# A change to a kernel

A Trainium2 kernel in Tile for eight cores. Each change is traced through the code before it is run; then its result is given, and at the end why.

## The inputs

From the reference program:

~~~python
kernel_name = 'mk_flamingo_gated_d1_seqx_r8_0825c8'
~~~

The reference program's inputs, by name, type and shape, before any split over the cores:

~~~text
x: bfloat16 [16, 64, 256]
ctx_1024: bfloat16 [16, 64, 128]
g_xattn: bfloat16 [1]
g_ffn: bfloat16 [1]
L0_xattn_Wq: bfloat16 [256, 2048]
L0_xattn_Wk: bfloat16 [128, 2048]
L0_xattn_Wv: bfloat16 [128, 2048]
L0_xattn_Wo: bfloat16 [2048, 256]
L0_xattn_gq: bfloat16 [128]
L0_xattn_gk: bfloat16 [128]
L0_ffn_ln1_w: bfloat16 [256]
L0_ffn_ln2_w: bfloat16 [256]
L0_ffn_wq: bfloat16 [256, 2048]
L0_ffn_wk: bfloat16 [256, 2048]
L0_ffn_wv: bfloat16 [256, 2048]
L0_ffn_wo: bfloat16 [2048, 256]
L0_ffn_gate_w: bfloat16 [16, 256]
L0_ffn_eg_w: bfloat16 [16, 176, 256]
L0_ffn_eu_w: bfloat16 [16, 176, 256]
L0_ffn_ed_w: bfloat16 [16, 256, 176]
L0_ffn_sg_w: bfloat16 [352, 256]
L0_ffn_su_w: bfloat16 [352, 256]
L0_ffn_sd_w: bfloat16 [256, 352]
~~~

## The kernel

This version passes the check below.

~~~python
import numpy as np
import concourse.bass as bass
from concourse import mybir
BF = mybir.dt.bfloat16
F32 = mybir.dt.float32
ACT = mybir.ActivationFunctionType
ALU = mybir.AluOpType
AX = mybir.AxisListType
ET = mybir.EngineType
R8 = ("core_a", "core_b", "hbm")
def input_shard_spec():
    return {
        "x": (R8, None, None),
        "ctx_1024": (R8, None, None),
        "L0_ffn_eg_w": (R8, None, None),
        "L0_ffn_eu_w": (R8, None, None),
        "L0_ffn_ed_w": (R8, None, None),
    }
def kernel(tc, ins, outs):
    nc = tc.nc
    with (
        tc.sbuf_pool(name="w", bufs=1) as W,
        tc.sbuf_pool(name="a", bufs=1) as A,
        tc.sbuf_pool(name="d", bufs=3) as D,
        tc.sbuf_pool(name="m", bufs=4) as M,
        tc.psum_pool(name="pp", bufs=4) as PP,
        tc.psum_pool(name="ps", bufs=2) as PS,
        tc.psum_pool(name="po", bufs=1) as PO,
        tc.psum_pool(name="pt", bufs=1) as PT,
        tc.manual_schedule(engines={ET.PE, ET.SP, ET.Activation, ET.DVE, ET.Pool}),
    ):
        body(tc, nc, ins, outs, W, A, D, M, PP, PS, PO, PT)
def body(tc, nc, ins, outs, W, A, D, M, PP, PS, PO, PT):
    out = outs[0]
    groups = [list(range(8))]
    GR = [(0, 8), (8, 12), (12, 16)]
    nc.scalar.preload_act_table_set("natural_log_exp_and_others")
    ident = A.tile([128, 128], BF, name="ident")
    nc.gpsimd.memset(ident[:], 0.0)
    nc.gpsimd.affine_select(out=ident[:], in_=ident[:], pattern=[[-1, 128]], compare_op=ALU.not_equal,
                            fill=1.0, base=0, channel_multiplier=1)
    ones = A.tile([128, 64], BF, name="ones")
    nc.vector.memset(ones[:], 1.0)
    eps = A.tile([128, 4], F32, name="eps")
    for i, v in enumerate((1e-5, 1e-11, 128e-5, 1e-6)):
        nc.vector.memset(eps[:, i:i + 1], v)
    xt = A.tile([128, 256], BF, name="xt")
    nc.sync.dma_start(out=xt[:], in_=ins["x"].rearrange("b s c -> (b s) c"))
    ctx = A.tile([128, 128], BF, name="ctx")
    nc.sync.dma_start(out=ctx[:], in_=ins["ctx_1024"].rearrange("b s c -> (b s) c"))
    parn = A.tile([6, 128], BF, name="parn")
    nc.gpsimd.dma_start(out=parn[0:1, :], in_=ins["L0_xattn_gq"].rearrange("(o p) -> o p", o=1))
    nc.gpsimd.dma_start(out=parn[1:2, :], in_=ins["L0_xattn_gk"].rearrange("(o p) -> o p", o=1))
    nc.gpsimd.dma_start(out=parn[2:4, :], in_=ins["L0_ffn_ln1_w"].rearrange("(k p) -> k p", p=128))
    nc.gpsimd.dma_start(out=parn[4:6, :], in_=ins["L0_ffn_ln2_w"].rearrange("(k p) -> k p", p=128))
    gg = A.tile([128, 2], F32, name="gg")
    nc.gpsimd.dma_start(out=gg[:, 0:1], in_=ins["g_xattn"].rearrange("(o p) -> o p", o=1).broadcast_to([128, 1]))
    nc.gpsimd.dma_start(out=gg[:, 1:2], in_=ins["g_ffn"].rearrange("(o p) -> o p", o=1).broadcast_to([128, 1]))
    def load_n(name, parts, kk):
        ts = []
        w = 2048 // parts
        v = ins[name].rearrange("(k p) n -> p k n", p=128)
        for i in range(parts):
            t = W.tile([128, kk, w], BF, name=f"{name}_{i}")
            nc.sync.dma_start(out=t[:], in_=v[:, :, i * w:(i + 1) * w])
            ts.append(t)
        return ts
    def load_o(name):
        ts = []
        v = ins[name].rearrange("(h p) n -> p h n", p=128)
        for i in range(2):
            t = W.tile([128, 8, 256], BF, name=f"{name}_{i}")
            nc.sync.dma_start(out=t[:], in_=v[:, i * 8:(i + 1) * 8, :])
            ts.append(t)
        return ts
    Wk = load_n("L0_xattn_Wk", 2, 1)
    Wq = load_n("L0_xattn_Wq", 4, 2)
    Wv = load_n("L0_xattn_Wv", 2, 1)
    Wo = load_o("L0_xattn_Wo")
    egn = W.tile([128, 2, 3, 256], BF, name="egn")
    edn = W.tile([128, 2, 384], BF, name="edn")
    mf = np.where(np.tril(np.ones((64, 64))) > 0, 0.0, -1e9).astype(np.float32)
    mtab = nc.inline_tensor(np.concatenate([mf, mf], 0))
    mask = A.tile([128, 64], BF, name="mask")
    nc.gpsimd.dma_start(out=mask[:], in_=mtab[:, :])
    gate = A.tile([16, 256], BF, name="gate")
    nc.gpsimd.dma_start(out=gate[:], in_=ins["L0_ffn_gate_w"][:, :])
    pid = nc.gpsimd.partition_id()
    for m, (e, s) in enumerate((("L0_ffn_eg_w", "L0_ffn_sg_w"), ("L0_ffn_eu_w", "L0_ffn_su_w"))):
        nc.sync.dma_start(out=egn[:, m, 0:2, :], in_=ins[e][:, 0:128, :].rearrange("e p d -> p e d"))
        nc.gpsimd.dma_start(out=egn[96:128, m, 2, :], in_=ins[s][bass.ds(pid * 32, 32), :])
        for x in range(2):
            nc.sync.dma_start(out=egn[x * 48:(x + 1) * 48, m, 2, :], in_=ins[e][x, 128:176, :])
    edv = ins["L0_ffn_ed_w"].rearrange("e (k p) i -> p e k i", p=128)
    for x in range(2):
        nc.sync.dma_start(out=edn[:, :, x * 128:(x + 1) * 128], in_=edv[:, x, :, 0:128])
        nc.sync.dma_start(out=edn[:, :, 256 + x * 48:256 + (x + 1) * 48], in_=edv[:, x, :, 128:176])
    nc.gpsimd.dma_start(out=edn[:, :, 352:384],
                        in_=ins["L0_ffn_sd_w"][:, bass.ds(pid * 32, 32)].rearrange("(k p) i -> p k i", p=128))
    wq_k = [None] * 4
    for i in range(2):
        for j, nm in enumerate(("L0_ffn_wq", "L0_ffn_wk")):
            t = W.tile([128, 2, 1024], BF, name=f"{nm}{i}")
            last_qk = nc.sync.dma_start(out=t[:], in_=ins[nm].rearrange("(k p) n -> p k n", p=128)[:, :, i * 1024:(i + 1) * 1024])
            wq_k[j * 2 + i] = t
    wq, wk = wq_k[0:2], wq_k[2:4]
    wv = load_n("L0_ffn_wv", 2, 2)
    sgn = W.tile([96, 2, 256], BF, name="sgn")
    nc.sync.dma_start(out=sgn[:, 0, :], in_=ins["L0_ffn_sg_w"][256:352, :])
    nc.sync.dma_start(out=sgn[:, 1, :], in_=ins["L0_ffn_su_w"][256:352, :])
    sdn = W.tile([128, 2, 96], BF, name="sdn")
    nc.sync.dma_start(out=sdn[:], in_=ins["L0_ffn_sd_w"][:, 256:352].rearrange("(k p) i -> p k i", p=128))
    wo = load_o("L0_ffn_wo")
    tg = A.tile([128, 2], F32, name="tg")
    t_e = A.tile([128, 2], F32, name="t_e")
    t_s = A.tile([128, 2], F32, name="t_s")
    def tanh_act():
        nc.scalar.activation(t_e[:], gg[:], ACT.Abs)
        nc.scalar.activation(t_e[:], t_e[:], ACT.Exp, scale=-2.0)
        nc.scalar.activation(t_s[:], gg[:], ACT.Sign)
    def tanh_dve():
        nc.vector.tensor_scalar(out=tg[:], in0=t_e[:], scalar1=1.0, scalar2=None, op0=ALU.add)
        nc.vector.reciprocal(tg[:], tg[:])
        nc.vector.tensor_scalar(out=t_e[:], in0=t_e[:], scalar1=-1.0, scalar2=1.0, op0=ALU.mult, op1=ALU.add)
        nc.vector.tensor_mul(tg[:], tg[:], t_e[:])
        nc.vector.tensor_mul(tg[:], tg[:], t_s[:])
    tpb = PT.tile([128, 2, 512], BF, name="tpb")
    turn = [0]
    def tp_tile(n, w):
        turn[0] ^= 1
        return tpb[:, turn[0], 0:n * w].rearrange("p (n w) -> p n w", n=n)
    def warm(n, rows=128):
        w = PP.tile([128, 512], F32, name="warm", tag="mm")
        for _ in range(n):
            nc.tensor.matmul(w[0:64, :], lhsT=ones[:], rhs=ones[:, 0:1].broadcast_to([128, 512]),
                             start=True, stop=True)
    def copy(eng, out, in_):
        if eng == "a":
            nc.scalar.copy(out, in_)
        else:
            nc.vector.tensor_copy(out, in_)
    def stats(src, key):
        st = A.tile([128, 6], F32, name=f"st{key}")
        mv = A.tile([128, 2], F32, name=f"mv{key}")
        nc.vector.bn_stats(st[:], src)
        nc.vector.bn_aggr(mv[:], st[:])
        return mv
    def rsqrt(src, scale, bias, key, n=1):
        r = A.tile([128, n], F32, name=f"rs{key}")
        nc.scalar.activation(r[:], src, ACT.Ln, scale=scale, bias=bias)
        nc.scalar.activation(r[:], r[:], ACT.Exp, scale=-0.5)
        return r
    def transpose2(src, key, par=None, wcol=0):
        ps = tp_tile(2, 128)
        for k in range(2):
            nc.tensor.transpose(ps[:, k, :], src[:, k * 128:(k + 1) * 128], ident[:])
        dst = A.tile([128, 2, 128], BF, name=f"T{key}")
        if par is None:
            nc.vector.tensor_copy(dst[:], ps)
        else:
            nc.vector.tensor_scalar(out=dst[:, 0, :], in0=ps[:, 0, :], scalar1=par[:, wcol:wcol + 1],
                                    scalar2=None, op0=ALU.mult)
            nc.scalar.activation(dst[:, 1, :], ps[:, 1, :], ACT.Copy, scale=par[:, wcol + 1:wcol + 2])
        return dst
    warm(8)
    mv0 = stats(xt[:], "0")
    rs0 = rsqrt(mv0[:, 1:2], 1.0, eps[:, 0:1], "0")
    h0 = A.tile([128, 256], BF, name="h0")
    nc.vector.tensor_scalar(out=h0[:], in0=xt[:], scalar1=mv0[:, 0:1], scalar2=rs0[:, 0:1],
                            op0=ALU.subtract, op1=ALU.mult)
    ctp = tp_tile(1, 128)
    nc.tensor.transpose(ctp[:, 0, :], ctx[:], ident[:])
    ctxT = A.tile([128, 1, 128], BF, name="ctxT")
    nc.scalar.copy(ctxT[:], ctp)
    h0T = transpose2(h0, "0")
    kT = A.tile([128, 16, 128], BF, name="kT")
    ksq = A.tile([128, 16, 128], BF, name="ksq")
    par = A.tile([128, 6], F32, name="par")
    gqk = A.tile([128, 1], F32, name="gqk")
    for g in range(4):
        ps = PP.tile([128, 4, 128], F32, name="ps", tag="mm")
        for j in range(4):
            h = g * 4 + j
            nc.tensor.matmul(ps[:, j, :], lhsT=Wk[h // 8][:, 0, (h % 8) * 128:(h % 8 + 1) * 128], rhs=ctxT[:, 0, :],
                             start=True, stop=True)
        if g == 0:
            parp = tp_tile(1, 6)
            nc.tensor.transpose(parp[:, 0, :], parn[:], ident[0:6, 0:6])
            nc.vector.tensor_copy(par[:], parp[:, 0, :])
            nc.vector.tensor_mul(gqk[:], par[:, 0:1], par[:, 1:2])
        nc.scalar.activation(ksq[:, g * 4:g * 4 + 4, :], ps[:], ACT.Square)
        nc.vector.tensor_scalar(out=kT[:, g * 4:g * 4 + 4, :], in0=ps[:], scalar1=gqk[:, 0:1], scalar2=None,
                                op0=ALU.mult)
    def proj_T(w, hT, dst, g, eng, sq=None, sqe=None):
        ps = PP.tile([128, 4, 128], F32, name="ps", tag="mm")
        for j in range(4):
            h = g * 4 + j
            per = 16 // len(w)
            for k in range(2):
                nc.tensor.matmul(ps[:, j, :], lhsT=w[h // per][:, k, (h % per) * 128:(h % per + 1) * 128],
                                 rhs=hT[:, k, :], start=(k == 0), stop=(k == 1))
        d = dst[:, g * 4:g * 4 + 4, :]
        copy(eng, d, ps[:])
        if sq is not None:
            sqe.tensor_mul(sq[:, g * 4:g * 4 + 4, :], d, d)
    def proj_V(wsrc, aT, kk, dst, g, engs):
        for b in range(2):
            ps = PP.tile([128, 4, 128], F32, name="ps", tag="mm")
            for k in range(kk):
                for p in range(2):
                    w = wsrc[g][:, k, :].rearrange("p (h t d) -> p t h d", t=2, d=128)[:, p, :, :]
                    nc.tensor.matmul(ps[p * 64:(p + 1) * 64, :, :], lhsT=aT[:, k, b * 64:(b + 1) * 64], rhs=w,
                                     start=(k == 0), stop=(k == kk - 1), skip_group_check=True)
            copy(engs[b], dst[:, b, g * 4:(g + 1) * 4, :], ps[:])
    def scores(qT, kTt, gr, masked):
        h0_, h1_ = gr
        n = h1_ - h0_
        s = PS.tile([128, n, 64], F32, name="s", tag="s")
        if masked:
            for b in range(2):
                nc.tensor.matmul(s[b * 64:(b + 1) * 64, :, :], lhsT=ident[:, b * 64:(b + 1) * 64],
                                 rhs=mask[:].unsqueeze(1).broadcast_to([128, n, 64]), start=True, stop=False,
                                 skip_group_check=True)
        for j in range(n):
            h = h0_ + j
            for b in range(2):
                nc.tensor.matmul(s[b * 64:(b + 1) * 64, j, :], lhsT=qT[:, h, b * 64:(b + 1) * 64],
                                 rhs=kTt[:, h, b * 64:(b + 1) * 64], start=not masked, stop=True,
                                 skip_group_check=True)
        return s
    def p_transpose(P, gr, eng):
        n = (gr[1] - gr[0]) // 2
        pt = tp_tile(n, 128)
        for j in range(n):
            nc.tensor.transpose(pt[:, j, :], P[:, 2 * j:2 * j + 2, :], ident[:])
        pts = D.tile([128, n, 128], BF, name="pts", tag="pts")
        copy(eng, pts[:], pt)
        return pts
    def pv(gr, pts, V, oT):
        n = (gr[1] - gr[0]) // 2
        opp = [PP.tile([128, n, 128], F32, name=f"ops{p}", tag="mm") for p in range(2)]
        for hp in range(n):
            for b in range(2):
                for p in range(2):
                    nc.tensor.matmul(opp[p][:, hp, b * 64:(b + 1) * 64],
                                     lhsT=V[p * 64:(p + 1) * 64, b, gr[0] // 2 + hp, :],
                                     rhs=pts[p * 64:(p + 1) * 64, hp, b * 64:(b + 1) * 64],
                                     start=True, stop=True)
        oTv = oT[:, gr[0]:gr[1], :].rearrange("p (h t) q -> p t h q", t=2)
        nc.vector.tensor_copy(oTv[:, 0, :, :], opp[0][:])
        nc.scalar.copy(oTv[:, 1, :, :], opp[1][:])
    def oproj(oT, wo_t, o_ps, gr):
        for h in range(*gr):
            nc.tensor.matmul(o_ps[:], lhsT=oT[:, h, :], rhs=wo_t[h // 8][:, h % 8, :], start=(h == 0), stop=(h == 15))
    def bc(t, n):
        return t[:].unsqueeze(2).broadcast_to([128, n, 64])
    def exp_sum(S, scale, n):
        P = D.tile([128, n, 64], BF, name="P", tag="P")
        nc.scalar.activation(P[:], S[:], ACT.Exp, scale=scale)
        sm = D.tile([128, n], F32, name="sm", tag="sm")
        nc.vector.tensor_reduce(out=sm[:], in_=P[:], axis=AX.X, op=ALU.add)
        nc.vector.reciprocal(sm[:], sm[:])
        return P, sm
    def norm(eng, P, sm, n):
        Pn = D.tile([128, n, 64], BF, name="Pn", tag="Pn")
        eng.tensor_mul(Pn[:], P[:], bc(sm, n))
        return Pn
    def attn_out(Ps, V, oT, o_ps, wo_t, engs):
        pts = []
        for i, gr in enumerate(GR):
            pts.append(p_transpose(Ps[i], gr, engs[i]))
            if i >= 1:
                oproj(oT, wo_t, o_ps, GR[i - 1])
            pv(gr, pts[i], V, oT)
        oproj(oT, wo_t, o_ps, GR[-1])
    qT = A.tile([128, 16, 128], BF, name="qT")
    qsq = A.tile([128, 16, 128], BF, name="qsq")
    Rk = A.tile([128, 16, 64], F32, name="Rk")
    rq = A.tile([128, 16], F32, name="rq")
    def rk_make(g):
        ps = PS.tile([128, 8, 64], F32, name="rkp", tag="s")
        for b in range(2):
            nc.tensor.matmul(ps[b * 64:(b + 1) * 64, :, :], lhsT=ones[:, 0:64],
                             rhs=ksq[:, g * 8:(g + 1) * 8, b * 64:(b + 1) * 64], start=True, stop=True,
                             skip_group_check=True)
        nc.scalar.activation(Rk[:, g * 8:(g + 1) * 8, :], ps[:], ACT.Ln, scale=1.0 / 128, bias=eps[:, 0:1])
        nc.scalar.activation(Rk[:, g * 8:(g + 1) * 8, :], Rk[:, g * 8:(g + 1) * 8, :], ACT.Exp, scale=-0.5)
    def rq_make(gr):
        sqp = PO.tile([128, gr[1] - gr[0]], F32, name="sqp", tag="o")
        for h in range(*gr):
            nc.tensor.matmul(sqp[:, h - gr[0]:h - gr[0] + 1], lhsT=qsq[:, h, :], rhs=ones[:, 0:1], start=True, stop=True)
        r = rq[:, gr[0]:gr[1]]
        nc.scalar.activation(r, sqp[:], ACT.Ln, scale=1.0, bias=eps[:, 2:3])
        nc.scalar.activation(r, r, ACT.Exp, scale=-0.5)
    def soft0_a(gr, s):
        n = gr[1] - gr[0]
        S = D.tile([128, n, 64], F32, name="S", tag="S")
        nc.vector.tensor_mul(S[:], s[:], Rk[:, gr[0]:gr[1], :])
        mx = D.tile([128, n], F32, name="mx", tag="mx")
        nc.vector.reduce_max(mx[:], S[:], axis=AX.X)
        nc.vector.tensor_sub(S[:], S[:], bc(mx, n))
        return S
    def soft0_b(gr, S, eng):
        n = gr[1] - gr[0]
        eng.tensor_mul(S[:], S[:], rq[:, gr[0]:gr[1]].unsqueeze(2).broadcast_to([128, n, 64]))
        return exp_sum(S, 1.0, n)
    V0 = A.tile([128, 2, 8, 128], BF, name="V0")
    proj_T(Wq, h0T, qT, 0, "a", qsq, nc.gpsimd)
    rk_make(0)
    proj_T(Wq, h0T, qT, 1, "d", qsq, nc.gpsimd)
    s0 = scores(qT, kT, GR[0], False)
    S0 = soft0_a(GR[0], s0)
    proj_T(Wq, h0T, qT, 2, "a", qsq, nc.gpsimd)
    rk_make(1)
    rq_make((0, 8))
    s1 = scores(qT, kT, GR[1], False)
    S1 = soft0_a(GR[1], s1)
    proj_T(Wq, h0T, qT, 3, "a", qsq, nc.vector)
    s2 = scores(qT, kT, GR[2], False)
    tanh_act()
    proj_V(Wv, ctxT, 1, V0, 0, "aa")
    rq_make((8, 16))
    P0, m0 = soft0_b(GR[0], S0, nc.gpsimd)
    S2 = soft0_a(GR[2], s2)
    Pn0 = norm(nc.gpsimd, P0, m0, 8)
    P1, m1 = soft0_b(GR[1], S1, nc.vector)
    proj_V(Wv, ctxT, 1, V0, 1, "aa")
    P2, m2 = soft0_b(GR[2], S2, nc.gpsimd)
    Pn1 = norm(nc.vector, P1, m1, 4)
    Pn2 = norm(nc.vector, P2, m2, 4)
    tanh_dve()
    own = [W.tile([128, 768], BF, name=f"own{c}") for c in range(3)]
    gT = W.tile([128, 2, 16], BF, name="gT")
    def own_t(c):
        ps = PP.tile([128, 6, 128], BF, name="tpe", tag="mm")
        for m in range(2):
            for k in range(2):
                nc.tensor.transpose(ps[:, m * 2 + k, :], egn[:, m, c, k * 128:(k + 1) * 128], ident[:])
        for k in range(2):
            nc.tensor.transpose(ps[:, 4 + k, :], edn[:, k, c * 128:(c + 1) * 128], ident[:])
        copy("a", own[c][:].rearrange("p (a j) -> p a j", a=6), ps[:])
    o0 = PO.tile([128, 256], F32, name="o0", tag="o")
    oT = A.tile([128, 16, 128], BF, name="oT0")
    attn_out([Pn0, Pn1, Pn2], V0, oT, o0, Wo, "aaa")
    x1 = A.tile([128, 256], F32, name="x1")
    nc.vector.scalar_tensor_tensor(out=x1[:], in0=o0[:], scalar=tg[:, 0:1], in1=xt[:], op0=ALU.mult, op1=ALU.add)
    mv1 = stats(x1[:], "1")
    c1 = rsqrt(mv1[:, 1:2], 1.0 + 1e-6, eps[:, 1:2], "c1")
    h1 = A.tile([128, 256], BF, name="h1")
    nc.vector.tensor_scalar(out=h1[:], in0=x1[:], scalar1=mv1[:, 0:1], scalar2=c1[:, 0:1],
                            op0=ALU.subtract, op1=ALU.mult)
    own_t(0)
    own_t(1)
    h1T = transpose2(h1, "1", par, 2)
    rs1 = rsqrt(mv1[:, 1:2], 1.0, eps[:, 0:1], "1")
    hid = A.tile([128, 256], F32, name="hid")
    nc.gpsimd.tensor_scalar(out=hid[:], in0=x1[:], scalar1=mv1[:, 0:1], scalar2=rs1[:, 0:1],
                            op0=ALU.subtract, op1=ALU.mult)
    q2 = A.tile([128, 16, 128], BF, name="q2")
    k2 = A.tile([128, 16, 128], BF, name="k2")
    sc = float(1.0 / np.sqrt(128.0))
    def soft1(gr, s):
        n = gr[1] - gr[0]
        S = D.tile([128, n, 64], F32, name="S", tag="S")
        mx = D.tile([128, n], F32, name="mx", tag="mx")
        nc.vector.reduce_max(mx[:], s[:], axis=AX.X)
        nc.vector.tensor_sub(S[:], s[:], bc(mx, n))
        return S
    V2 = A.tile([128, 2, 8, 128], BF, name="V2")
    proj_T(wq, h1T, q2, 0, "a")
    proj_T(wk, h1T, k2, 0, "d")
    proj_T(wq, h1T, q2, 1, "a")
    proj_T(wk, h1T, k2, 1, "d")
    proj_T(wq, h1T, q2, 2, "a")
    s0 = scores(q2, k2, GR[0], True)
    proj_T(wk, h1T, k2, 2, "a")
    S0 = soft1(GR[0], s0)
    proj_T(wq, h1T, q2, 3, "a")
    P0, m0 = exp_sum(S0, sc, 8)
    s1 = scores(q2, k2, GR[1], True)
    proj_T(wk, h1T, k2, 3, "a")
    S1 = soft1(GR[1], s1)
    s2 = scores(q2, k2, GR[2], True)
    proj_V(wv, h1T, 2, V2, 0, "aa")
    P1, m1 = exp_sum(S1, sc, 4)
    S2 = soft1(GR[2], s2)
    proj_V(wv, h1T, 2, V2, 1, "aa")
    P2, m2 = exp_sum(S2, sc, 4)
    own_t(2)
    gps = PP.tile([128, 2, 16], BF, name="tpg", tag="mm")
    for k in range(2):
        nc.tensor.transpose(gps[:, k, :], gate[:, k * 128:(k + 1) * 128], ident[0:16, 0:16])
    copy("a", gT[:], gps[:])
    wall = [W.tile([128, 8, 768], BF, name=f"wall{c}") for c in range(3)]
    cwx = A.tile([128, 8, 128], BF, name="cwx")
    nc.gpsimd.memset(cwx[:, :, 96:128], 1.0)
    with tc.collective(replica_groups=groups, shared_outs=[w[:] for w in wall], sems=3) as cc:
        incs = []
        for c in range(3):
            incs.append(cc.remote_dma_broadcast_einops(wall[c][:], own[c][:], remote_sem=cc.sems[c],
                                                       repeat="R p f -> S p R f"))
            if c == 0:
                tc.add_manual_dep(cc.last_trigger.ins, last_qk.ins.name,
                                  mybir.DependencyInfo(mybir.DependencyClass.Sync, mybir.DependencyReason.DATA),
                                  reason="weights of the attention go first")
        for c in range(3):
            cc.wait_inc(cc.sems[c], incs[c], acquire=[wall[c][:]])
    Pn0 = norm(nc.gpsimd, P0, m0, 8)
    Pn1 = norm(nc.vector, P1, m1, 4)
    Pn2 = norm(nc.vector, P2, m2, 4)
    sgT = W.tile([128, 2, 2, 96], BF, name="sgT")
    sdT = W.tile([96, 2, 128], BF, name="sdT")
    def shared_t():
        ps = PP.tile([128, 6, 128], BF, name="tps", tag="mm")
        for m in range(2):
            for k in range(2):
                nc.tensor.transpose(ps[:, m * 2 + k, 0:96], sgn[:, m, k * 128:(k + 1) * 128], ident[0:96, 0:96])
        for k in range(2):
            nc.tensor.transpose(ps[0:96, 4 + k, :], sdn[:, k, :], ident[:])
        copy("a", sgT[:].rearrange("p m k j -> p (m k) j"), ps[:, 0:4, 0:96])
        copy("a", sdT[:], ps[0:96, 4:6, :])
    shared_t()
    o1 = PO.tile([128, 256], F32, name="o1", tag="o")
    oT = A.tile([128, 16, 128], BF, name="oT1")
    attn_out([Pn0, Pn1, Pn2], V2, oT, o1, wo, "aaa")
    x2 = A.tile([128, 256], F32, name="x2")
    nc.vector.tensor_add(x2[:], o1[:], hid[:])
    junk = A.tile([128, 256], F32, name="junk")
    ss2 = A.tile([128, 1], F32, name="ss2")
    nc.scalar.activation(junk[:], x2[:], ACT.Square, accum_out=ss2[:])
    r2 = rsqrt(ss2[:], 1.0 / 256, eps[:, 3:4], "r2")
    nc.scalar.preload_act_table_set("silu_and_others")
    t = A.tile([128, 256], BF, name="t")
    nc.vector.tensor_scalar(out=t[:], in0=x2[:], scalar1=r2[:, 0:1], scalar2=None, op0=ALU.mult)
    warm(6)
    tT = transpose2(t, "t", par, 4)
    lg = PS.tile([128, 16], F32, name="lg", tag="s")
    for k in range(2):
        nc.tensor.matmul(lg[:], lhsT=tT[:, k, :], rhs=gT[:, k, :], start=(k == 0), stop=(k == 1))
    cw = A.tile([128, 16], BF, name="cw")
    base = A.tile([128, 256], F32, name="base")
    def router():
        top = A.tile([128, 8], F32, name="top")
        nc.vector.max(top[:], lg[:])
        lx = A.tile([128, 16], F32, name="lx")
        nc.vector.tensor_scalar(out=lx[:], in0=lg[:], scalar1=top[:, 0:1], scalar2=None, op0=ALU.subtract)
        th = A.tile([128, 16], F32, name="th")
        nc.scalar.activation(th[:], lx[:], ACT.Tanh, scale=0.5)
        mk = A.tile([128, 16], F32, name="mk")
        nc.vector.tensor_scalar(out=mk[:], in0=lg[:], scalar1=top[:, 5:6], scalar2=None, op0=ALU.is_ge)
        den = A.tile([128, 16], F32, name="den")
        nc.vector.tensor_scalar(out=den[:], in0=th[:], scalar1=-1.0, scalar2=1.0, op0=ALU.mult, op1=ALU.add)
        nc.vector.reciprocal(den[:], den[:])
        ex = A.tile([128, 16], F32, name="ex")
        nc.vector.scalar_tensor_tensor(out=ex[:], in0=th[:], scalar=1.0, in1=mk[:], op0=ALU.add, op1=ALU.mult)
        nc.vector.tensor_mul(ex[:], ex[:], den[:])
        es = A.tile([128, 1], F32, name="es")
        nc.vector.tensor_reduce(out=es[:], in_=ex[:], axis=AX.X, op=ALU.add)
        nc.vector.reciprocal(es[:], es[:])
        nc.vector.tensor_scalar(out=cw[:], in0=ex[:], scalar1=es[:, 0:1], scalar2=None, op0=ALU.mult)
        nc.gpsimd.tensor_copy(cwx[:, :, 0:96].rearrange("p r (e j) -> p r e j", e=2),
                              cw[:].rearrange("p (r e) -> p r e", e=2).unsqueeze(3).broadcast_to([128, 8, 2, 48]))
    mo = PO.tile([128, 256], F32, name="mo", tag="o")
    parts = [[None]] + [[(c, r) for r in range(q * 4, q * 4 + 4)] for c in range(3) for q in range(2)]
    state = {}
    def gu(i):
        part = parts[i]
        rows = 96 if part[0] is None else 128
        n = len(part)
        gp = PP.tile([128, 4, 128], F32, name="gp", tag="mm")
        up = PP.tile([128, 4, 128], F32, name="up", tag="mm")
        for m, dst in ((0, gp), (1, up)):
            for j, rc in enumerate(part):
                for k in range(2):
                    l = sgT[:, m, k, :] if rc is None else \
                        wall[rc[0]][:, rc[1], m * 256 + k * 128:m * 256 + (k + 1) * 128]
                    nc.tensor.matmul(dst[0:rows, j, :], lhsT=l, rhs=tT[:, k, :], start=(k == 0), stop=(k == 1))
        si = M.tile([128, 4, 128], BF, name="si", tag="si")
        nc.scalar.activation(si[0:rows, 0:n, :], gp[0:rows, 0:n, :], ACT.Silu)
        hh = M.tile([128, 4, 128], BF, name="hh", tag="hh")
        nc.vector.tensor_mul(hh[0:rows, 0:n, :], up[0:rows, 0:n, :], si[0:rows, 0:n, :])
        state[i] = hh
    def cwm(i):
        part = parts[i]
        if part[0] is None:
            return
        cp = PS.tile([128, 4, 128], F32, name="cp", tag="s")
        for j, (c, r) in enumerate(part):
            l = cwx[:, r, :] if c == 2 else cw[:, 2 * r + c:2 * r + c + 1].broadcast_to([128, 128])
            nc.tensor.matmul(cp[:, j, :], lhsT=l, rhs=ident[:], start=True, stop=True)
        cs = M.tile([128, 4, 128], BF, name="cs", tag="cs")
        nc.scalar.copy(cs[:], cp[:])
        hh = state[i]
        nc.vector.tensor_mul(hh[:], hh[:], cs[:])
    def down(i):
        for j, rc in enumerate(parts[i]):
            if rc is None:
                l, r_ = state[i][0:96, 0, :], sdT[:].rearrange("p k j -> p (k j)")
            else:
                l, r_ = state[i][:, j, :], wall[rc[0]][:, rc[1], 512:768]
            nc.tensor.matmul(mo[:], lhsT=l, rhs=r_, start=(i == 0), stop=(i == len(parts) - 1 and j == 3),
                             skip_group_check=True)
    n = len(parts)
    gu(0)
    router()
    gu(1)
    gu(2)
    nc.vector.scalar_tensor_tensor(out=base[:], in0=x2[:], scalar=tg[:, 1:2], in1=x1[:], op0=ALU.mult, op1=ALU.add)
    cwm(1)
    down(0)
    for i in range(3, n):
        gu(i)
        cwm(i - 1)
        down(i - 2)
    cwm(n - 1)
    for i in range(n - 2, n):
        down(i)
    fin = A.tile([128, 256], BF, name="fin")
    nc.vector.scalar_tensor_tensor(out=fin[:], in0=mo[:], scalar=tg[:, 1:2], in1=base[:], op0=ALU.mult, op1=ALU.add)
    every = A.tile([128, 8, 256], BF, name="every")
    with tc.collective(replica_groups=groups, shared_outs=[every[:]], sems=1, stream="fin") as cc:
        (recv,) = cc.sems
        inc = cc.remote_dma_broadcast_einops(every[:], fin[:], remote_sem=recv, repeat="R p f -> S p R f")
        cc.wait_inc(recv, inc, acquire=[every[:]])
    nc.sync.dma_start(out=out.rearrange("(r b) s c -> (b s) r c", r=8), in_=every[:])
~~~

## The check

Each version is built for the chip and then run in the instruction-level simulator with its race detector on. The run must end, and the outputs must be finite and agree with the reference within bounds. A version can fail by a data race, a semaphore race, a deadlock, NaN or inf, wrong values, a read of memory that it has not written, or a refusal by the build. The simulator fills memory that was never written with NaN and refuses most reads of bytes that still belong to an earlier tile. Tile gives a tile its slot at its first write; tiles of one tag take their slots in the order in which the code first writes them, while other ready work may be reordered; a deadlock over slots is found when the kernel is built.

## Change 1, to the kernel above

~~~diff
--- before.py
+++ after.py
@@ -21,7 +21,7 @@
     with (
         tc.sbuf_pool(name="w", bufs=1) as W,
         tc.sbuf_pool(name="a", bufs=1) as A,
-        tc.sbuf_pool(name="d", bufs=3) as D,
+        tc.sbuf_pool(name="d", bufs=8) as D,
         tc.sbuf_pool(name="m", bufs=4) as M,
         tc.psum_pool(name="pp", bufs=4) as PP,
         tc.psum_pool(name="ps", bufs=2) as PS,
@@ -33,8 +33,7 @@
 def body(tc, nc, ins, outs, W, A, D, M, PP, PS, PO, PT):
     out = outs[0]
     groups = [list(range(8))]
-    GR = [(0, 8), (8, 12), (12, 16)]
-    nc.scalar.preload_act_table_set("natural_log_exp_and_others")
+    GR = [(0, 4), (4, 8), (8, 12), (12, 16)]
     ident = A.tile([128, 128], BF, name="ident")
     nc.gpsimd.memset(ident[:], 0.0)
     nc.gpsimd.affine_select(out=ident[:], in_=ident[:], pattern=[[-1, 128]], compare_op=ALU.not_equal,
@@ -47,12 +46,14 @@
     xt = A.tile([128, 256], BF, name="xt")
     nc.sync.dma_start(out=xt[:], in_=ins["x"].rearrange("b s c -> (b s) c"))
     ctx = A.tile([128, 128], BF, name="ctx")
-    nc.sync.dma_start(out=ctx[:], in_=ins["ctx_1024"].rearrange("b s c -> (b s) c"))
-    parn = A.tile([6, 128], BF, name="parn")
-    nc.gpsimd.dma_start(out=parn[0:1, :], in_=ins["L0_xattn_gq"].rearrange("(o p) -> o p", o=1))
-    nc.gpsimd.dma_start(out=parn[1:2, :], in_=ins["L0_xattn_gk"].rearrange("(o p) -> o p", o=1))
-    nc.gpsimd.dma_start(out=parn[2:4, :], in_=ins["L0_ffn_ln1_w"].rearrange("(k p) -> k p", p=128))
-    nc.gpsimd.dma_start(out=parn[4:6, :], in_=ins["L0_ffn_ln2_w"].rearrange("(k p) -> k p", p=128))
+    nc.scalar.dma_start(out=ctx[:], in_=ins["ctx_1024"].rearrange("b s c -> (b s) c"))
+    gqn = A.tile([2, 128], BF, name="gqn")
+    nc.scalar.dma_start(out=gqn[0:1, :], in_=ins["L0_xattn_gq"].rearrange("(o p) -> o p", o=1))
+    nc.scalar.dma_start(out=gqn[1:2, :], in_=ins["L0_xattn_gk"].rearrange("(o p) -> o p", o=1))
+    nc.scalar.preload_act_table_set("natural_log_exp_and_others")
+    parn = A.tile([4, 128], BF, name="parn")
+    nc.gpsimd.dma_start(out=parn[0:2, :], in_=ins["L0_ffn_ln1_w"].rearrange("(k p) -> k p", p=128))
+    nc.gpsimd.dma_start(out=parn[2:4, :], in_=ins["L0_ffn_ln2_w"].rearrange("(k p) -> k p", p=128))
     gg = A.tile([128, 2], F32, name="gg")
     nc.gpsimd.dma_start(out=gg[:, 0:1], in_=ins["g_xattn"].rearrange("(o p) -> o p", o=1).broadcast_to([128, 1]))
     nc.gpsimd.dma_start(out=gg[:, 1:2], in_=ins["g_ffn"].rearrange("(o p) -> o p", o=1).broadcast_to([128, 1]))
@@ -124,10 +125,10 @@
         nc.vector.tensor_scalar(out=t_e[:], in0=t_e[:], scalar1=-1.0, scalar2=1.0, op0=ALU.mult, op1=ALU.add)
         nc.vector.tensor_mul(tg[:], tg[:], t_e[:])
         nc.vector.tensor_mul(tg[:], tg[:], t_s[:])
-    tpb = PT.tile([128, 2, 512], BF, name="tpb")
+    tpb = PT.tile([128, 4, 256], BF, name="tpb")
     turn = [0]
     def tp_tile(n, w):
-        turn[0] ^= 1
+        turn[0] = (turn[0] + 1) % 4
         return tpb[:, turn[0], 0:n * w].rearrange("p (n w) -> p n w", n=n)
     def warm(n, rows=128):
         w = PP.tile([128, 512], F32, name="warm", tag="mm")
@@ -150,7 +151,7 @@
         nc.scalar.activation(r[:], src, ACT.Ln, scale=scale, bias=bias)
         nc.scalar.activation(r[:], r[:], ACT.Exp, scale=-0.5)
         return r
-    def transpose2(src, key, par=None, wcol=0):
+    def transpose2(src, key, par=None, wcol=0, both=False):
         ps = tp_tile(2, 128)
         for k in range(2):
             nc.tensor.transpose(ps[:, k, :], src[:, k * 128:(k + 1) * 128], ident[:])
@@ -160,37 +161,42 @@
         else:
             nc.vector.tensor_scalar(out=dst[:, 0, :], in0=ps[:, 0, :], scalar1=par[:, wcol:wcol + 1],
                                     scalar2=None, op0=ALU.mult)
-            nc.scalar.activation(dst[:, 1, :], ps[:, 1, :], ACT.Copy, scale=par[:, wcol + 1:wcol + 2])
+            if both:
+                nc.vector.tensor_scalar(out=dst[:, 1, :], in0=ps[:, 1, :], scalar1=par[:, wcol + 1:wcol + 2],
+                                        scalar2=None, op0=ALU.mult)
+            else:
+                nc.scalar.activation(dst[:, 1, :], ps[:, 1, :], ACT.Copy, scale=par[:, wcol + 1:wcol + 2])
         return dst
-    warm(8)
+    warm(9)
     mv0 = stats(xt[:], "0")
     rs0 = rsqrt(mv0[:, 1:2], 1.0, eps[:, 0:1], "0")
     h0 = A.tile([128, 256], BF, name="h0")
-    nc.vector.tensor_scalar(out=h0[:], in0=xt[:], scalar1=mv0[:, 0:1], scalar2=rs0[:, 0:1],
-                            op0=ALU.subtract, op1=ALU.mult)
     ctp = tp_tile(1, 128)
     nc.tensor.transpose(ctp[:, 0, :], ctx[:], ident[:])
     ctxT = A.tile([128, 1, 128], BF, name="ctxT")
     nc.scalar.copy(ctxT[:], ctp)
-    h0T = transpose2(h0, "0")
+    nc.vector.tensor_scalar(out=h0[:], in0=xt[:], scalar1=mv0[:, 0:1], scalar2=rs0[:, 0:1],
+                            op0=ALU.subtract, op1=ALU.mult)
+    gqp = tp_tile(1, 2)
+    nc.tensor.transpose(gqp[:, 0, :], gqn[:], ident[0:2, 0:2])
+    gqf = A.tile([128, 2], F32, name="gqf")
+    gqk = A.tile([128, 1], F32, name="gqk")
+    nc.vector.tensor_copy(gqf[:], gqp[:, 0, :])
+    nc.vector.tensor_mul(gqk[:], gqf[:, 0:1], gqf[:, 1:2])
+    warm(2)
     kT = A.tile([128, 16, 128], BF, name="kT")
     ksq = A.tile([128, 16, 128], BF, name="ksq")
-    par = A.tile([128, 6], F32, name="par")
-    gqk = A.tile([128, 1], F32, name="gqk")
     for g in range(4):
         ps = PP.tile([128, 4, 128], F32, name="ps", tag="mm")
         for j in range(4):
             h = g * 4 + j
             nc.tensor.matmul(ps[:, j, :], lhsT=Wk[h // 8][:, 0, (h % 8) * 128:(h % 8 + 1) * 128], rhs=ctxT[:, 0, :],
                              start=True, stop=True)
-        if g == 0:
-            parp = tp_tile(1, 6)
-            nc.tensor.transpose(parp[:, 0, :], parn[:], ident[0:6, 0:6])
-            nc.vector.tensor_copy(par[:], parp[:, 0, :])
-            nc.vector.tensor_mul(gqk[:], par[:, 0:1], par[:, 1:2])
         nc.scalar.activation(ksq[:, g * 4:g * 4 + 4, :], ps[:], ACT.Square)
         nc.vector.tensor_scalar(out=kT[:, g * 4:g * 4 + 4, :], in0=ps[:], scalar1=gqk[:, 0:1], scalar2=None,
                                 op0=ALU.mult)
+        if g == 0:
+            h0T = transpose2(h0, "0")
     def proj_T(w, hT, dst, g, eng, sq=None, sqe=None):
         ps = PP.tile([128, 4, 128], F32, name="ps", tag="mm")
         for j in range(4):
@@ -266,13 +272,17 @@
         eng.tensor_mul(Pn[:], P[:], bc(sm, n))
         return Pn
     def attn_out(Ps, V, oT, o_ps, wo_t, engs):
-        pts = []
-        for i, gr in enumerate(GR):
-            pts.append(p_transpose(Ps[i], gr, engs[i]))
-            if i >= 1:
-                oproj(oT, wo_t, o_ps, GR[i - 1])
-            pv(gr, pts[i], V, oT)
-        oproj(oT, wo_t, o_ps, GR[-1])
+        pts = [p_transpose(Ps[i], GR[i], engs[i]) for i in range(2)]
+        pv(GR[0], pts[0], V, oT)
+        pts.append(p_transpose(Ps[2], GR[2], engs[2]))
+        pv(GR[1], pts[1], V, oT)
+        oproj(oT, wo_t, o_ps, GR[0])
+        pts.append(p_transpose(Ps[3], GR[3], engs[3]))
+        pv(GR[2], pts[2], V, oT)
+        oproj(oT, wo_t, o_ps, GR[1])
+        pv(GR[3], pts[3], V, oT)
+        oproj(oT, wo_t, o_ps, GR[2])
+        oproj(oT, wo_t, o_ps, GR[3])
     qT = A.tile([128, 16, 128], BF, name="qT")
     qsq = A.tile([128, 16, 128], BF, name="qsq")
     Rk = A.tile([128, 16, 64], F32, name="Rk")
@@ -302,32 +312,48 @@
         return S
     def soft0_b(gr, S, eng):
         n = gr[1] - gr[0]
-        eng.tensor_mul(S[:], S[:], rq[:, gr[0]:gr[1]].unsqueeze(2).broadcast_to([128, n, 64]))
-        return exp_sum(S, 1.0, n)
+        if eng is not None:
+            eng.tensor_mul(S[:], S[:], rq[:, gr[0]:gr[1]].unsqueeze(2).broadcast_to([128, n, 64]))
+            return exp_sum(S, 1.0, n)
+        P = D.tile([128, n, 64], BF, name="P", tag="P")
+        sm = D.tile([128, n], F32, name="sm", tag="sm")
+        for j in range(n):
+            nc.scalar.activation(P[:, j, :], S[:, j, :], ACT.Exp, scale=rq[:, gr[0] + j:gr[0] + j + 1],
+                                 accum_out=sm[:, j:j + 1])
+        nc.vector.reciprocal(sm[:], sm[:])
+        return P, sm
     V0 = A.tile([128, 2, 8, 128], BF, name="V0")
-    proj_T(Wq, h0T, qT, 0, "a", qsq, nc.gpsimd)
+    par = A.tile([128, 4], F32, name="par")
     rk_make(0)
+    proj_T(Wq, h0T, qT, 0, "d", qsq, nc.gpsimd)
+    rk_make(1)
     proj_T(Wq, h0T, qT, 1, "d", qsq, nc.gpsimd)
     s0 = scores(qT, kT, GR[0], False)
     S0 = soft0_a(GR[0], s0)
     proj_T(Wq, h0T, qT, 2, "a", qsq, nc.gpsimd)
-    rk_make(1)
-    rq_make((0, 8))
     s1 = scores(qT, kT, GR[1], False)
     S1 = soft0_a(GR[1], s1)
+    proj_V(Wv, ctxT, 1, V0, 0, "aa")
+    rq_make((0, 8))
     proj_T(Wq, h0T, qT, 3, "a", qsq, nc.vector)
     s2 = scores(qT, kT, GR[2], False)
+    P0, m0 = soft0_b(GR[0], S0, nc.gpsimd)
+    P1, m1 = soft0_b(GR[1], S1, nc.gpsimd)
+    S2 = soft0_a(GR[2], s2)
+    s3 = scores(qT, kT, GR[3], False)
+    rq_make((8, 16))
+    proj_V(Wv, ctxT, 1, V0, 1, "da")
+    P2, m2 = soft0_b(GR[2], S2, None)
+    S3 = soft0_a(GR[3], s3)
+    Pn0 = norm(nc.gpsimd, P0, m0, 4)
+    Pn1 = norm(nc.gpsimd, P1, m1, 4)
+    Pn2 = norm(nc.vector, P2, m2, 4)
+    P3, m3 = soft0_b(GR[3], S3, None)
     tanh_act()
-    proj_V(Wv, ctxT, 1, V0, 0, "aa")
-    rq_make((8, 16))
-    P0, m0 = soft0_b(GR[0], S0, nc.gpsimd)
-    S2 = soft0_a(GR[2], s2)
-    Pn0 = norm(nc.gpsimd, P0, m0, 8)
-    P1, m1 = soft0_b(GR[1], S1, nc.vector)
-    proj_V(Wv, ctxT, 1, V0, 1, "aa")
-    P2, m2 = soft0_b(GR[2], S2, nc.gpsimd)
-    Pn1 = norm(nc.vector, P1, m1, 4)
-    Pn2 = norm(nc.vector, P2, m2, 4)
+    Pn3 = norm(nc.vector, P3, m3, 4)
+    parp = tp_tile(1, 4)
+    nc.tensor.transpose(parp[:, 0, :], parn[:], ident[0:4, 0:4])
+    nc.vector.tensor_copy(par[:], parp[:, 0, :])
     tanh_dve()
     own = [W.tile([128, 768], BF, name=f"own{c}") for c in range(3)]
     gT = W.tile([128, 2, 16], BF, name="gT")
@@ -338,10 +364,10 @@
                 nc.tensor.transpose(ps[:, m * 2 + k, :], egn[:, m, c, k * 128:(k + 1) * 128], ident[:])
         for k in range(2):
             nc.tensor.transpose(ps[:, 4 + k, :], edn[:, k, c * 128:(c + 1) * 128], ident[:])
-        copy("a", own[c][:].rearrange("p (a j) -> p a j", a=6), ps[:])
+        return lambda: copy("a", own[c][:].rearrange("p (a j) -> p a j", a=6), ps[:])
     o0 = PO.tile([128, 256], F32, name="o0", tag="o")
     oT = A.tile([128, 16, 128], BF, name="oT0")
-    attn_out([Pn0, Pn1, Pn2], V0, oT, o0, Wo, "aaa")
+    attn_out([Pn0, Pn1, Pn2, Pn3], V0, oT, o0, Wo, "aaaa")
     x1 = A.tile([128, 256], F32, name="x1")
     nc.vector.scalar_tensor_tensor(out=x1[:], in0=o0[:], scalar=tg[:, 0:1], in1=xt[:], op0=ALU.mult, op1=ALU.add)
     mv1 = stats(x1[:], "1")
@@ -349,10 +375,12 @@
     h1 = A.tile([128, 256], BF, name="h1")
     nc.vector.tensor_scalar(out=h1[:], in0=x1[:], scalar1=mv1[:, 0:1], scalar2=c1[:, 0:1],
                             op0=ALU.subtract, op1=ALU.mult)
-    own_t(0)
-    own_t(1)
-    h1T = transpose2(h1, "1", par, 2)
+    ev = [own_t(0), own_t(1)]
+    warm(2)
+    h1T = transpose2(h1, "1", par, 0)
+    ev[0]()
     rs1 = rsqrt(mv1[:, 1:2], 1.0, eps[:, 0:1], "1")
+    warm(1)
     hid = A.tile([128, 256], F32, name="hid")
     nc.gpsimd.tensor_scalar(out=hid[:], in0=x1[:], scalar1=mv1[:, 0:1], scalar2=rs1[:, 0:1],
                             op0=ALU.subtract, op1=ALU.mult)
@@ -371,22 +399,26 @@
     proj_T(wk, h1T, k2, 0, "d")
     proj_T(wq, h1T, q2, 1, "a")
     proj_T(wk, h1T, k2, 1, "d")
+    s0 = scores(q2, k2, GR[0], True)
     proj_T(wq, h1T, q2, 2, "a")
-    s0 = scores(q2, k2, GR[0], True)
+    S0 = soft1(GR[0], s0)
+    s1 = scores(q2, k2, GR[1], True)
     proj_T(wk, h1T, k2, 2, "a")
-    S0 = soft1(GR[0], s0)
+    P0, m0 = exp_sum(S0, sc, 4)
+    S1 = soft1(GR[1], s1)
     proj_T(wq, h1T, q2, 3, "a")
-    P0, m0 = exp_sum(S0, sc, 8)
-    s1 = scores(q2, k2, GR[1], True)
+    s2 = scores(q2, k2, GR[2], True)
     proj_T(wk, h1T, k2, 3, "a")
-    S1 = soft1(GR[1], s1)
-    s2 = scores(q2, k2, GR[2], True)
-    proj_V(wv, h1T, 2, V2, 0, "aa")
     P1, m1 = exp_sum(S1, sc, 4)
     S2 = soft1(GR[2], s2)
+    proj_V(wv, h1T, 2, V2, 0, "aa")
+    s3 = scores(q2, k2, GR[3], True)
+    P2, m2 = exp_sum(S2, sc, 4)
+    S3 = soft1(GR[3], s3)
     proj_V(wv, h1T, 2, V2, 1, "aa")
-    P2, m2 = exp_sum(S2, sc, 4)
-    own_t(2)
+    P3, m3 = exp_sum(S3, sc, 4)
+    ev[1]()
+    own_t(2)()
     gps = PP.tile([128, 2, 16], BF, name="tpg", tag="mm")
     for k in range(2):
         nc.tensor.transpose(gps[:, k, :], gate[:, k * 128:(k + 1) * 128], ident[0:16, 0:16])
@@ -394,6 +426,10 @@
     wall = [W.tile([128, 8, 768], BF, name=f"wall{c}") for c in range(3)]
     cwx = A.tile([128, 8, 128], BF, name="cwx")
     nc.gpsimd.memset(cwx[:, :, 96:128], 1.0)
+    Pn0 = norm(nc.gpsimd, P0, m0, 4)
+    Pn1 = norm(nc.gpsimd, P1, m1, 4)
+    Pn2 = norm(nc.vector, P2, m2, 4)
+    Pn3 = norm(nc.vector, P3, m3, 4)
     with tc.collective(replica_groups=groups, shared_outs=[w[:] for w in wall], sems=3) as cc:
         incs = []
         for c in range(3):
@@ -405,9 +441,6 @@
                                   reason="weights of the attention go first")
         for c in range(3):
             cc.wait_inc(cc.sems[c], incs[c], acquire=[wall[c][:]])
-    Pn0 = norm(nc.gpsimd, P0, m0, 8)
-    Pn1 = norm(nc.vector, P1, m1, 4)
-    Pn2 = norm(nc.vector, P2, m2, 4)
     sgT = W.tile([128, 2, 2, 96], BF, name="sgT")
     sdT = W.tile([96, 2, 128], BF, name="sdT")
     def shared_t():
@@ -422,7 +455,7 @@
     shared_t()
     o1 = PO.tile([128, 256], F32, name="o1", tag="o")
     oT = A.tile([128, 16, 128], BF, name="oT1")
-    attn_out([Pn0, Pn1, Pn2], V2, oT, o1, wo, "aaa")
+    attn_out([Pn0, Pn1, Pn2, Pn3], V2, oT, o1, wo, "aaaa")
     x2 = A.tile([128, 256], F32, name="x2")
     nc.vector.tensor_add(x2[:], o1[:], hid[:])
     junk = A.tile([128, 256], F32, name="junk")
@@ -432,8 +465,8 @@
     nc.scalar.preload_act_table_set("silu_and_others")
     t = A.tile([128, 256], BF, name="t")
     nc.vector.tensor_scalar(out=t[:], in0=x2[:], scalar1=r2[:, 0:1], scalar2=None, op0=ALU.mult)
-    warm(6)
-    tT = transpose2(t, "t", par, 4)
+    warm(3)
+    tT = transpose2(t, "t", par, 2, True)
     lg = PS.tile([128, 16], F32, name="lg", tag="s")
     for k in range(2):
         nc.tensor.matmul(lg[:], lhsT=tT[:, k, :], rhs=gT[:, k, :], start=(k == 0), stop=(k == 1))
~~~

### Trace

1. The hunks in order.
   - `D` goes to bufs=8. `GR` becomes four groups of four heads. The table preload moves below three new scalar-queue loads.
   - `parn` shrinks to [4,128], and the gq and gk rows move to `gqn` [2,128].
   - `tpb` becomes [128,4,256] with `turn` modulo 4.
   - `transpose2` gains `both`. The warm counts change. `h0` moves after the ctx transpose, `gqk` is built early, and `h0T` is built inside the k loop.
   - `attn_out` is written out for four groups.
   - `soft0_b` gains a path with `accum_out`, and the layer-0 order changes. `par` is built late with 4 columns.
   - `own_t` returns its copy as a lambda, so `ev` holds mm slots.
   - The layer-1 order changes, and the norms move before the collective. `transpose2(t, "t", par, 2, True)` reads the new column.

2. Space in `D`. Before, three slots of S (2 KiB), P, Pn and pts (1 KiB each) made 15 KiB. Now eight slots of 1 KiB, 512, 512 and 512 bytes make 20 KiB, plus about 0.5 KiB for sm and mx. `W` is about 104 KiB (`wall` alone is 36864 bytes). `A` is about 62 KiB (twelve 4 KiB tiles and about 14 KiB of small ones). `M` is 12 KiB. The sum is near 198 KiB, and the Trainium skill's SBUF page gives about 208 KiB usable, so more than 9 KiB remain.

3. PSUM. `tpb` is 4*256*2 = 2048 bytes, one bank as before. PP 4, PS 2, PO 1 and PT 1 make eight banks. The largest view is n*w = 2*128 = 256 columns: `transpose2` uses 256, ctx 128, gqp 2, parp 4, and `p_transpose` with n = (4-0)//2 = 2 uses 256. Every view fits its quarter. All column counts are even and every quarter starts at a multiple of 512 bytes, so the paired two-byte writes of a transpose land in place.

4. Can PE write one quarter while ACT or DVE reads another quarter of the same bank? All quarters belong to the single tile `tpb`, and Tile serializes any same-bank pair of engines within a tensor. The wait always points to an earlier line, so these waits alone give order without a cycle.

5. Parameter columns. `gqn` rows 0 and 1 are loaded, transposed with `ident[0:2, 0:2]`, copied to `gqf`, and multiplied into `gqk`, all before the k loop reads `gqk`. `parn` rows 0:2 are ln1 and 2:4 are ln2. `par` is written after `Pn3`; `h1T` reads columns 0 and 1, and `tT` reads 2 and 3. The old columns 2 and 4 shift by two, so both users match.

6. `h0T`. `h0` is written before the loop, `transpose2(h0, "0")` runs at g == 0, and its first reader is the first `proj_T(Wq, h0T, ...)` after the loop. The inner `ps` is local to `transpose2`. `par` is None there, so the later assignment of the name does not matter.

7. Layer-0 heads. Group 0 needs heads 0..3: `proj_T` 0 writes 0..3 and 1 writes 4..7, both before s0. s1 reads 4..7. s2 reads 8..11 after `proj_T` 2, and s3 reads 12..15 after `proj_T` 3. `Rk` 0..7 and 8..15 are made before S0. `rq_make((0, 8))` follows the squares of groups 0 and 1; `rq_make((8, 16))` follows those of 2 and 3. P0 and P1 read rq 0..7; P2 and P3 read rq 8..15. Every producer is earlier.

8. The new exponent path. For j = 0, head 8: in `S[:, 0, :]`, scale `rq[:, 8:9]`, output `P[:, 0, :]`, sum to `sm[:, 0:1]`. For j = 3 the scale is `rq[:, 11:12]` and the sum `sm[:, 3:4]`. All four columns are written before the reciprocal. Is an fp32 [128,1] scale legal? The Trainium skill's ScalarE page allows scale as a per-partition pointer and has an accumulator output along the free dimension. Subtracting the maximum before multiplying by rq is valid because rq is positive. `accum_out` starting afresh matches `ss2`, which the passing code never clears.

9. PS slots, two of them. The order is rkp(0), rkp(1), s0, s1, s2, s3. S0 is emitted before s1, S1 before s2, and S2 before s3, so at most two tiles are live. Layer 1 follows the same pattern with `soft1`. In PO, sqp(0,8), sqp(8,16) and o0 are each read by ACT or DVE before the next first write. Neither tag stalls.

10. Crossing order among layer-0 engines. ACT runs the proj_V copies, the rq activations, the proj_T 3 copy, exp P0, exp P1, rq 8..15, the b1 copy, the P2 exps and the P3 exps. DVE runs the square of group 3, the P0 and P1 sums, S2, the b0 copy, the P2 reciprocal, S3, Pn2, then the P3 reciprocal. P2 waits on S2, which is earlier on DVE; the P2 reciprocal waits on P2, whose ACT predecessors need nothing later on DVE. P3 waits on S3, which stands before the P3 reciprocal. No circle.

11. `attn_out`. Trips: transposes 0 and 1, pv 0 (two mm tiles), transpose 2, pv 1 (two more), oproj 0, transpose 3, pv 2, oproj 1, pv 3, oproj 2, oproj 3. pv 2 reuses the tiles of pv 0, whose copies come earlier on DVE and ACT. oproj starts at h == 0 and stops at h == 15 in order; its bank is `o_ps` alone. Each head slice of oT is written by a pv before its oproj. Pts, P and Pn use eight slots for eight tiles in all.

12. The deferred `ev`. `own_t(0)` and `own_t(1)` hold two of four mm slots, and `warm(2)` takes a third. `ev[0]()` then frees one. `ev[1]()` comes only after all the projections. Do the projections between starve? Slots are taken from a free pool at the first write, so they cycle through the remaining three; each projection uses one tile and its copy stands before `ev[1]()` on ACT or on DVE. A strict rotation by index would block here, but the documented allocator hands out free slots. Then `own_t(2)()` copies, and all three `own` tiles are written before the collective sends them. The lambda binds `c` and `ps` of its own call, so the deferral keeps the right tile.

13. Layer-1 heads: s0 and s1 read 0..7 after projections 0 and 1 of both; s2 reads 8..11 after wk 2; s3 reads 12..15 after wk 3. The mask matmul opens each quadrant pair of a 1 KiB tile with start=True, and the heads then add into bits already set. Pn0 and Pn1 move before the collective on Pool; their inputs P and m are earlier, and nothing in them needs the collective.

14. Weighing. Indices, producers, banks and space close. The riskiest new access is the mm slot held by `own_t(1)` across eleven later tiles; the allocation from free slots, with three left and one tile per projection, closes it. The forecast is that the version passes, with a small remainder for a slot deadlock.

Verdict before the run: it passes the check (chance of passing: 85 in 100).

### Result

The version passed the check.

## Why change 1 passed

A near version deadlocked:

~~~text
concourse.bass_interp.DeadlockException: Deadlock detected!
Tile Pn_466 (needed by I-467, InstTensorTensor from kernel.py::272) is waiting for a slot of tag 'Pn' (without tag= or offset=, a tile's tag is its name) of pool 'd' (bufs=3); all of that tag's slots are held by Pn_450, Pn_452, Pn_454.
If the tiles on a line above must be live at the same time, raise bufs= for their tag or give some of them another tag.
Core 0, ins I-469, InstTensorCopy from kernel.py::356 deadlocked waiting for instruction I-467, InstTensorTensor from kernel.py::272 to start in instruction I-469
[cut]
~~~

From that version to this one:

~~~diff
--- before.py
+++ after.py
@@ -22,5 +22,5 @@
         tc.sbuf_pool(name="w", bufs=1) as W,
         tc.sbuf_pool(name="a", bufs=1) as A,
-        tc.sbuf_pool(name="d", bufs=3) as D,
+        tc.sbuf_pool(name="d", bufs=8) as D,
         tc.sbuf_pool(name="m", bufs=4) as M,
         tc.psum_pool(name="pp", bufs=4) as PP,
~~~

The version holds because tag `Pn` now has room for every tile that is live at once. `GR` has four groups, so the first layer emits `Pn0` to `Pn3`, all before `attn_out` transposes the first of them; only those PE transposes free a slot. With `bufs=8`, `Pn3 = norm(nc.vector, P3, m3, 4)` finds a free slot. Both layers together need eight `Pn` tiles.

The near version differs in one line, `bufs=3`. Its message says `Pn_466`, needed by I-467, waits while `Pn_450`, `Pn_452` and `Pn_454` hold all slots: most likely `Pn3` behind `Pn0` to `Pn2`. I-469, a tensor copy that fits `nc.vector.tensor_copy(par[:], parp[:, 0, :])`, waits for I-467 to start. The message is cut there; the circle likely closes through `tpb`: the transposes of `Pn0` write the bank that I-469 reads, Tile serializes two engines on one bank, so they wait for I-469 while I-469 waits for I-467.

The kernel before the change also had `bufs=3`, but its three groups made only three `Pn` tiles per layer, so none waited for a transpose of its own layer.

The deciding rule is the slot rule of the check and the message: tiles live together need that many slots.

On a chip. No chip run of this version is shown, and a pass in the simulator leaves that open.

The trace in hindsight. Step 11 decided it with "Pts, P and Pn use eight slots for eight tiles in all", which is true (four per layer, two layers), but no step showed that four `Pn` tiles are live together or what three slots would do. Step 10 stops before `Pn3` and the `par` copy.

Step 12, "each projection uses one tile", is false: `proj_V` takes two, one per `b`. Step 14 repeats "one tile per projection", and its "eleven later tiles" is false: two warm tiles, eight from `proj_T` and four from `proj_V` make 14.

Step 12 leans on free-slot allocation for the `mm` tile held by `own_t(1)`; the pass settles that no deadlock arises there in the build and simulator.

To carry over. When a change splits work into more groups, count for each pool tag the tiles first written before the first instruction that releases one, and compare that count with `bufs`. Then check whether the releasing instruction itself waits behind the blocked write, as through a shared PSUM bank.
